# A change to a kernel

A Trainium2 kernel in raw Bass. Each change is traced through the code before it is run; then its result is given, and at the end why.

## The inputs

From the reference program:

~~~python
kernel_name = 'mk_lm_tower_d1_tok_ids512_r4_755688'
~~~

The reference program's inputs, by name, type and shape:

~~~text
x: int32 [32, 512]
L0_tok_pos_table: float32 [512, 128]
L0_tok_nest_table: float32 [16, 128]
L0_tok_seg_table: float32 [8, 128]
L0_tok_W: float32 [384, 128]
L0_attn_qkv_w: float32 [384, 128]
L0_attn_qkv_b: float32 [384]
L0_attn_out_w: float32 [128, 128]
L0_attn_out_b: float32 [128]
L0_ffn_gate_w: float32 [4, 128]
L0_ffn_thr_w: float32 [1, 128]
L0_ffn_fc1_w: float32 [4, 128, 128]
L0_ffn_lora_A: float32 [4, 128, 16]
L0_ffn_lora_B: float32 [4, 16, 128]
L0_ffn_fc2_w: float32 [4, 128, 128]
~~~

## The kernel

This version passes the check below. Parts that the changes do not touch are left out, as marked.

~~~python
from contextlib import ExitStack
import concourse.bass as bass
from concourse import mybir
ALU = mybir.AluOpType
ACT = mybir.ActivationFunctionType
AX = mybir.AxisListType
F32 = mybir.dt.float32
BF16 = mybir.dt.bfloat16
I32 = mybir.dt.int32
P = 128
NSEQ, S = 32, 512
NT = S // P
NH, HC = 8, 16
NE, NR = 4, 16
Q = 32
NNEST, NSEG = 16, 8
SEGROW = 64
HOT = 96
STK = 6 * HC
KROWS = STK + 3 * NH
SLOTS = 16
WREP = 1
TILES = NH * NT
MSTART = 8
RING, MIX = 3, 4
U = 4
HB, H2 = 5, 2
PE_ORDER = [("max", 0), ("scores", 0), ("product", 0), ("scores", 1), ("max", 1), ("values", 0)]
PRODUCTS = [
    ("project", -2), ("v", 3), ("q", 3), ("low", -3), ("k", 3), ("xn2T", -2), ("out", -3), ("gates", -2),
    ("turn_gates", -2), ("fc1_0", -2), ("fc1_1", -2), ("embed", 4), ("mT", 1), ("fc1_2", -2), ("fc1_3", -2), ("none", None),
]
BESIDE = {3: 3, 7: 7, 11: 12}
ACT_WORK = [
    (2, 1, "v", 3, 0), (4, 0, "ctx", -1, 1), (5, 1, "qk", 3, 0), (5, 2, "xn2T", -2, 0), (6, 2, "qk", 3, 1),
    (8, 0, "gates", -2, 0), (9, 0, "gate_exp", -2, 0), (9, 1, "relu", -2, 0), (10, 1, "relu", -2, 1),
    (12, 0, "mT", 1, 0), (12, 0, "ctx", 0, 0), (12, 1, "wT", -2, 0), (13, 1, "relu", -2, 2), (14, 1, "relu", -2, 3),
]
DVE_WORK = [
    (0, 1, "add_attention", -2, 0), (1, 0, "stats2", -2, 0), (1, 1, "stats2", -2, 1), (2, 0, "moments2", -2, 0),
    (2, 1, "add_qk", 3, 0), (4, 0, "weigh", -3, 0), (5, 0, "add_qk", 3, 1), (6, 1, "finish", -3, 0), (7, 1, "invert_den", -1, 0),
    (8, 1, "gate", -2, 0), (9, 1, "gate", -2, 1), (9, 2, "hot", 4, 0), (10, 0, "gate", -2, 2), (10, 0, "gate", -2, 3),
    (11, 1, "add_pos", 4, 0), (12, 0, "stats1", 4, 0), (12, 1, "stats1", 4, 1), (13, 0, "moments1", 4, 0),
]
POOL_WORK = [
    ("add_bias", 3, 0), ("rstd2", -2, 0), ("norm2", -2, 0), ("scale", 3, 0), ("scale", 3, 1),
    ("second", 3, 0), ("residual", 3, 0), ("third", 3, 0), ("second", 3, 1), ("residual", 3, 1), ("third", 3, 1),
    ("v", 3, 0), ("normalise", -1, 0), ("rstd1", 4, 0),
]
SP_WORK = [
    ("ids", 4, 0), ("den_out", -1, 1), ("den_in", -1, 0), ("piece", 3, (0, 0)), ("piece", 3, (0, 1)),
    ("out", -3, 0), ("rden_out", -1, 0), ("piece", 3, (0, 2)), ("piece", 3, (1, 0)), ("rden_in", -1, 0),
    ("piece", 3, (1, 1)), ("piece", 3, (1, 2)), ("den_out", 0, 0), ("max_in", 1, 0), ("weights_out", -2, 0),
    ("rstd_out", 4, 0), ("weights_in", -2, 0), ("rstd_in", 4, 0), ("stack", 3, 0), ("stack", 3, 1),
]
EPS = 1e-5
QSCALE = HC ** -0.5
STACK = [(0, 0, 3), (3 * HC, 1, 2), (5 * HC, 2, 1)]
def tower(nc, x, posT, catT, consts, ident, tokW, qkvT, qkb, bv, ob, woT, wo_q, gateT, fc1T, loA, loBT, fc2T, out):
    ids_dram = nc.dram_tensor("ids_dram", (NSEQ, 2, S), BF16, kind="Internal").ap()
    stack_dram = nc.dram_tensor("stack_dram", (2, HC, 3, NH, S), BF16, kind="Internal").ap()
    den_dram = nc.dram_tensor("den_dram", (NH, S), F32, kind="Internal").ap()
    rden_dram = nc.dram_tensor("rden_dram", (2, 4, 2, S), F32, kind="Internal").ap()
    rstd_dram = nc.dram_tensor("rstd_dram", (S,), F32, kind="Internal").ap()
    w_dram = nc.dram_tensor("w_dram", (NE, WREP, S), F32, kind="Internal").ap()
    with ExitStack() as ctx:
        def sb(name, shape, dt=F32):
            return ctx.enter_context(nc.sbuf_tensor(name, shape, dt))
        def sem(name):
            return ctx.enter_context(nc.semaphore(name))
        sc = ctx.enter_context(nc.psum_tensor("sc", [P, RING, S], F32))
        pv = ctx.enter_context(nc.psum_tensor("pv", [P, S], F32))
        mix = ctx.enter_context(nc.psum_tensor("mix", [P, MIX, S], F32))
        def aux(name, n=NT):
            bank = mix[:, (3 * [p for p, _ in PRODUCTS].index(name) + 1) % MIX]
            return bank if n == 1 else bank.rearrange("p (j n) -> p j n", j=n)
        def max_bank(m):
            return mix[:, (3 * ((MSTART + m // 2) % SLOTS) + 2 * (m % 2)) % MIX]
# ... lines 79 to 83 left out
        id32 = sb("id32", [P, P])
# ... lines 85 to 103 left out
        minus_half = sb("minus_half", [P, NT])
        eps_sb = sb("eps_sb", [P, NT])
        after = sb("after", [P, 1])
# ... lines 107 to 109 left out
        tab = [probs[0:HOT, 5, 0, :], probs[0:HOT, 5, 1, :], probs[0:HOT, 7, 0, :], probs[0:HOT, 7, 1, :]]
        tab16 = probs[0:HOT, 3, 1, :].bitcast(BF16).rearrange("p (i n) -> p i n", i=2)
        ids_b = sb("ids_b", [HOT, S], BF16)
        onehot = sb("onehot", [HOT, S], BF16)
        h_sb = sb("h_sb", [P, NT, P])
        hb_sb = sb("hb_sb", [P, HB, NT, P])
        bn1 = sb("bn1", [P, NT, 6])
        mv1 = sb("mv1", [P, NT, 2])
        ve1 = sb("ve1", [P, NT])
        rstd1 = sb("rstd1", [P, NT])
        rstdb = sb("rstdb", [P, S])
        v32 = sb("v32", [P, NT, NH, HC])
        qk32 = sb("qk32", [P, 2, S])
        qkr = sb("qkr", [P, 2, S])
        pieces = sb("pieces", [P, 2, 3, S], BF16)
        vals = sb("vals", [P, U, NT, NH, Q])
        qstk = sb("qstk", [P, U, NH, S], BF16)
        kstk = sb("kstk", [P, U, NH, S], BF16)
        negmax = sb("negmax", [P, NH, NT])
        mres = sb("mres", [P, NT, NH])
        mpc = sb("mpc", [P, NT, 3, NH], BF16)
        mT = sb("mT", [3 * NH, S], BF16)
# ... lines 132 to 139 left out
        mv2 = sb("mv2", [P, NT, 2])
        ve2 = sb("ve2", [P, NT])
        rstd2 = sb("rstd2", [P, NT])
        xn2 = sb("xn2", [P, NT, P])
        xn2T = sb("xn2T", [P, S])
# ... lines 145 to 148 left out
        gden = sb("gden", [P, NT, 2])
        grec = sb("grec", [P, NT, 2])
        gsm = sb("gsm", [P, NT, NE])
        gad = sb("gad", [P, NT, NE])
        gsel = sb("gsel", [P, NT, NE])
        wsum = sb("wsum", [P, NT])
        wsafe = sb("wsafe", [P, NT])
        wrec = sb("wrec", [P, NT])
        wts = sb("wts", [P, 2 * NT, NE])
        wT = sb("wT", [NT * NE, P])
        wrow = sb("wrow", [P, S])
        hid = sb("hid", [P, NE, S])
        low = sb("low", [P, S])
        centre = hid[:, 0, 384:512]
        qkvT_sb = hid[:, 0, 0:384].rearrange("p (i n) -> p i n", i=3)
        qkvC = hid[:, 1, 0:384].rearrange("p (i n) -> p i n", i=3)
        posWT = hid[:, 2, :]
        catWT = hid[:, 3, 0:HOT]
        out_sb = sb("out_sb", [P, NT, P])
# ... lines 168 to 176 left out
        s_table = sem("s_table")
        s_idsout = sem("s_idsout")
        s_const = sem("s_const")
        s_pconst = sem("s_pconst")
        s_ids = sem("s_ids")
        s_hot = sem("s_hot")
        s_embmm, s_h, s_hb = sem("s_embmm"), sem("s_h"), sem("s_hb")
        s_bn1, s_mv1, s_ve1, s_rstd1 = (sem(n) for n in ("s_bn1", "s_mv1", "s_ve1", "s_rstd1"))
        s_rstdout, s_rstdin = sem("s_rstdout"), sem("s_rstdin")
        s_centre, s_foldmm, s_fold, s_fold2mm, s_pos = (sem(n) for n in ("s_centre", "s_foldmm", "s_fold", "s_fold2mm", "s_pos"))
        s_raw, s_scaled = sem("s_raw"), sem("s_scaled")
        s_v32, s_vpos = sem("s_v32"), sem("s_vpos")
        s_qmm, s_kmm, s_vmm = sem("s_qmm"), sem("s_kmm"), sem("s_vmm")
        s_qk32 = sem("s_qk32")
        s_v = sem("s_v")
        s_pc0, s_res0, s_pc1, s_pc2 = sem("s_pc0"), sem("s_res0"), sem("s_pc1"), sem("s_pc2")
        s_pcout = [sem(f"s_pcout{a}") for a in "qk"]
        s_stk = [sem(f"s_stk{a}") for a in "qk"]
        s_mxmm, s_max = sem("s_mxmm"), sem("s_max")
# ... lines 196 to 203 left out
        s_bn2, s_mv2, s_ve2, s_rstd2, s_xn2 = sem("s_bn2"), sem("s_mv2"), sem("s_ve2"), sem("s_rstd2"), sem("s_xn2")
# ... lines 205 to 210 left out
        s_wTmm, s_wT, s_wout, s_win = sem("s_wTmm"), sem("s_wT"), sem("s_wout"), sem("s_win")
        s_fc1mm, s_hid = sem("s_fc1mm"), sem("s_hid")
        s_lomm, s_low = sem("s_lomm"), sem("s_low")
        s_outmm, s_out, s_store = sem("s_outmm"), sem("s_out"), sem("s_store")
        def upto(eng, s, b, per=1, k=None):
            k = per if k is None else k
            if isinstance(b, int):
                value = min(per * b + k, per * NSEQ)
                if value > 0:
                    eng.wait_ge(s, value)
            else:
                eng.wait_ge(s, b * per + k)
        def ring_free(eng, s, b, i):
            upto(eng, s, b, TILES, i - RING + 1 if i >= RING else min(i - 1, 0))
        def runs(b):
            return not isinstance(b, int) or 0 <= b < NSEQ
        def steps(eng, step):
            for t in range(-4, NSEQ + 3):
                step(t, t % U)
        block = ctx.enter_context(nc.Block())
        @block.sync
        def _(sp):
            sp.dma_start(xi, x).then_inc(s_x, 16)
            for dst, src in [(posT_sb, posT), (tokW_sb[:], tokW), (catT_sb[:], catT), (const_sb[:], consts), (id32[:], ident)]:
                sp.dma_start(dst, src).then_inc(s_emb_w, 16)
            sp.wait_ge(s_idset, 2)
            sp.dma_start(ids_dram, ids_sb[:]).then_inc(s_idsout, 16)
# ... lines 238 to 241 left out
            def load_ids(b):
                upto(sp, s_hot, b - 1)
                sp.dma_start(ids_b[0:SEGROW, :], ids_dram[b, 0].partition_broadcast(SEGROW)).then_inc(s_ids, 16)
                sp.dma_start(ids_b[SEGROW:HOT, :], ids_dram[b, 1].partition_broadcast(HOT - SEGROW)).then_inc(s_ids, 16)
            def store_piece(b, side, p):
                upto(sp, (s_pc0, s_pc1, s_pc2)[p], b, 2, side + 1)
                if p == 0:
                    upto(sp, s_stk[side], b - 1, 48)
                sp.dma_start(stack_dram[side, :, p].rearrange("c h s -> h c s"),
                             pieces[:, side, p, :]).then_inc(s_pcout[side], 16)
            def load_qstack(b, u):
                upto(sp, s_pcout[0], b, 48)
                upto(sp, s_score, b - U, TILES)
                for row, p, n in STACK:
                    sp.dma_start(qstk[row:row + n * HC, u, :, :],
                                 stack_dram[0, :, p].unsqueeze(1).broadcast_to([HC, n, NH, S])).then_inc(s_stk[0], 16)
            def load_kstack(b, u):
                upto(sp, s_pcout[1], b, 48)
                upto(sp, s_score, b - U, TILES)
                for row, _, n in STACK:
                    sp.dma_start(kstk[row:row + n * HC, u, :, :], stack_dram[1, :, 0:n]).then_inc(s_stk[1], 16)
            def store_den(b, g, u):
                upto(sp, s_ctx, b, 2, g + 1)
                upto(sp, s_denin, b - 1, 16)
                row = (HC, 0)[g]
                sp.dma_start(den_dram[4 * g:4 * g + 4], ctx_sb[row:P:Q, u % 2, g, :]).then_inc(s_denout, 16)
            def store_weights(b):
                upto(sp, s_wT, b)
                upto(sp, s_win, b - 1, 16)
                for r in range(WREP):
                    sp.dma_start(w_dram[:, r].rearrange("e (j n) -> j e n", n=P), wT[:]).then_inc(s_wout, 16)
            def load_max(b, u):
                upto(sp, s_mT, b)
                sp.dma_start(qstk[STK:KROWS, u, :, :],
                             mT[:].unsqueeze(1).broadcast_to([3 * NH, NH, S])).then_inc(s_mrow, 16)
            def load_den(b):
                upto(sp, s_denout, b, 32)
                upto(sp, s_rden, b - 1)
                sp.dma_start(den[:], den_dram.rearrange("h (k s) -> (h k) s", s=Q)).then_inc(s_denin, 16)
            def store_rden(b):
                for g in range(2):
                    upto(sp, s_rdin[g], b - 1, 16)
                upto(sp, s_rden, b)
                for g in range(2):
                    sp.dma_start(rden_dram[g, :, g].rearrange("q (k s) -> q k s", s=Q),
                                 rden[64 * g:64 * g + 64, :]).then_inc(s_rdout, 16)
            def load_rden(b):
                for g in range(2):
                    upto(sp, s_ctxh, b - 1, 2, g + 1)
                    if g == 0:
                        upto(sp, s_rdout, b, 32)
                    sp.dma_start(rdenb[:, g, :],
                                 rden_dram[g].rearrange("q a s -> (q a) s").unsqueeze(1).broadcast_to([8, HC, S])
                                 ).then_inc(s_rdin[g], 16)
            def store_rstd(b):
                upto(sp, s_rstd1, b)
                upto(sp, s_rstdin, b - 1, 16)
                sp.dma_start(rstd_dram.rearrange("(j p) -> p j", p=P), rstd1[:],
                             allow_slow_non_contiguous=True).then_inc(s_rstdout, 16)
            def load_rstd(b):
                upto(sp, s_scaled, b - 1, 2)
                upto(sp, s_rstdout, b, 16)
                sp.dma_start(rstdb[:], rstd_dram.partition_broadcast(P)).then_inc(s_rstdin, 16)
            def load_weights(b):
                upto(sp, s_low, b - 1)
                upto(sp, s_wout, b, 16 * WREP)
                sp.dma_start(wrow[:], w_dram.rearrange("e r s -> (e r) s").unsqueeze(1).broadcast_to([NE * WREP, Q // WREP, S])
                             ).then_inc(s_win, 16)
            def store_out(b):
                upto(sp, s_out, b)
                sp.dma_start(out[b].rearrange("(j p) d -> p j d", p=P), out_sb[:]).then_inc(s_store, 16)
            work = {
# ... lines 314 to 327 left out
            def step(t, u):
                for name, ahead, part in SP_WORK:
                    if runs(t + ahead):
                        work[name](t + ahead, (u + ahead) % U, part)
            nc.disable_value_cache = True
            steps(sp, step)
            nc.disable_value_cache = False
            sp.wait_ge(s_store, 16 * NSEQ)
        @block.gpsimd
        def _(pool):
            for v in range(U):
                pool.memset(vals[:, v, :, 0:4, HC:Q], 1.0).then_inc(s_pconst, 1)
                pool.memset(vals[:, v, :, 4:NH, 0:HC], 1.0).then_inc(s_pconst, 1)
            def rstd(b, mv, ve, rs, s_mv, s_ve, s_rs):
                upto(pool, s_mv, b, NT)
                pool.tensor_tensor(ve[:], mv[:, :, 1], eps_sb[:], ALU.add).then_inc(s_ve, 1)
                upto(pool, s_ve, b)
                pool.tensor_tensor(rs[:], ve[:], minus_half[:], ALU.pow).then_inc(s_rs, 1)
            def rstd_first(b):
                upto(pool, s_v, b - 1, 2)
                upto(pool, s_rstdout, b - 1, 16)
                rstd(b, mv1, ve1, rstd1, s_mv1, s_ve1, s_rstd1)
            def rstd_second(b):
                upto(pool, s_xn2, b - 1)
                rstd(b, mv2, ve2, rstd2, s_mv2, s_ve2, s_rstd2)
            def add_bias(b, u):
                upto(pool, s_h, b)
                upto(pool, s_h2, b - HB)
                pool.tensor_tensor(hb_sb[:, b % HB], h_sb[:], obias[:].unsqueeze(1).broadcast_to([P, NT, P]),
                                   ALU.add).then_inc(s_hb, 1)
            def residual(b, side):
                upto(pool, s_pc0, b, 2, side + 1)
                pool.tensor_tensor(qkr[:, side, :], qk32[:, side, :], pieces[:, side, 0, :],
                                   ALU.subtract).then_inc(s_res0, 1)
            def second(b, side):
                upto(pool, s_pc0, b, 2, side + 1)
                upto(pool, s_pcout[side], b - 1, 48)
                pool.tensor_tensor(pieces[:, side, 1, :], qk32[:, side, :], pieces[:, side, 0, :],
                                   ALU.subtract).then_inc(s_pc1, 1)
            def norm2(b, u):
                upto(pool, s_mv2, b, NT)
                upto(pool, s_xn2Tmm, b - 1)
                pool.tensor_tensor(xn2[:], h2[:, b % H2], mv2[:, :, 0:1].broadcast_to([P, NT, P]),
                                   ALU.subtract).then_inc(s_hc2, 1)
                upto(pool, s_rstd2, b)
                upto(pool, s_hc2, b)
                pool.tensor_tensor(xn2[:], xn2[:], rstd2[:].unsqueeze(2).broadcast_to([P, NT, P]),
                                   ALU.mult).then_inc(s_xn2, 1)
            def third(b, side):
                upto(pool, s_pc1, b, 2, side + 1)
                upto(pool, s_res0, b, 2, side + 1)
                upto(pool, s_pcout[side], b - 1, 48)
                pool.tensor_tensor(pieces[:, side, 2, :], qkr[:, side, :], pieces[:, side, 1, :],
                                   ALU.subtract).then_inc(s_pc2, 1)
            def scale(b, side):
                upto(pool, s_rstdin, b, 16)
                upto(pool, s_raw, b, 2, side + 1)
                pool.tensor_tensor(qk32[:, side, :], qk32[:, side, :], rstdb[:], ALU.mult).then_inc(s_scaled, 1)
            def value(b, u):
                upto(pool, s_v32, b)
                pool.tensor_tensor(v32[:], v32[:], posV[:].rearrange("p j (h c) -> p j h c", h=NH),
                                   ALU.add).then_inc(s_vpos, 1)
                upto(pool, s_vpos, b)
                upto(pool, s_rstd1, b)
                upto(pool, s_pv, b - U, 8)
                for g, col in ((0, 0), (1, HC)):
                    pool.tensor_tensor(vals[:, u, :, 4 * g:4 * g + 4, col:col + HC], v32[:, :, 4 * g:4 * g + 4],
                                       rstd1[:].unsqueeze(2).unsqueeze(3).broadcast_to([P, NT, 4, HC]),
                                       ALU.mult).then_inc(s_v, 1)
            def normalise(b, u):
                for g in range(2):
                    upto(pool, s_rdin[g], b, 16)
                    pool.tensor_tensor(ctxh[:, g, :], ctx_sb[:, u % 2, g, :], rdenb[:, g, :],
                                       ALU.mult).then_inc(s_ctxh, 1)
                upto(pool, s_ctxh, b, 2)
                upto(pool, s_projmm, b - 1)
                pool.tensor_tensor(ctxn[:], ctxh[:, 0, :], ctxh[:, 1, :], ALU.add).then_inc(s_ctxn, 1)
# ... lines 405 to 419 left out
            def step(t, u):
                for name, ahead, part in POOL_WORK:
                    if runs(t + ahead):
                        work[name](t + ahead, (u + ahead) % U, part)
            steps(pool, step)
        @block.scalar
        def _(act):
# ... lines 427 to 434 left out
            act.wait_ge(s_foldmm, 1)
            act.copy(posWT, sc[:, 0]).then_inc(s_fold, 1)
            act.wait_ge(s_foldmm, 2)
            act.copy(catWT, sc[:, 1, 0:HOT]).then_inc(s_fold, 1)
            act.wait_ge(s_foldmm, 3)
            act.mul(qkvC[:, 0], sc[:, 2, 0:P], QSCALE).then_inc(s_fold, 1)
            act.copy(qkvC[:, 1:3], sc[:, 2, P:3 * P].rearrange("p (i n) -> p i n", i=2)).then_inc(s_fold, 1)
            for side in range(2):
                act.wait_ge(s_fold2mm, 2 + side)
                act.copy(posQK[:, side, :], sc[:, 1 + side]).then_inc(s_pos, 1)
            act.wait_ge(s_fold2mm, 4)
            act.copy(posV[:], mix[:, 3].rearrange("p (j n) -> p j n", j=NT)).then_inc(s_pos, 1)
            act.wait_ge(s_const, 4)
            for u in range(1, U):
                act.dma_start(kstk[STK:KROWS, u, :, :], kstk[STK:KROWS, 0, :, :]).then_inc(s_heads, 16)
            def exp(b, i):
                c = i // 2
                upto(act, s_score, b, TILES, i + 1)
                if i % 8 == 0:
                    upto(act, s_pv, b, 8, 2 * (c // 4) - 2)
                act.activation(probs[:, c % 8, i % 2], sc[:, i % RING], ACT.Exp).then_inc(s_exp, 1)
            def copy_qk(b, side):
                upto(act, s_scaled, b, 2, side + 1)
                act.activation(qk32[:, side, :], qk32[:, side, :], ACT.Identity,
                               bias=(qb_sb[:], qkb_sb[:, 1:2])[side]).then_inc(s_qk32, 1)
                upto(act, s_qk32, b, 2, side + 1)
                upto(act, s_pcout[side], b - 1, 48)
                act.copy(pieces[:, side, 0, :], qk32[:, side, :]).then_inc(s_pc0, 1)
            def copy_v(b):
                upto(act, s_vmm, b)
                upto(act, s_v, b - 1, 2)
                act.copy(v32[:], aux("v", 1).rearrange("p (j h c) -> p j h c", j=NT, h=NH)).then_inc(s_v32, 1)
            def copy_mT(b):
                upto(act, s_mTmm, b)
                upto(act, s_mrow, b - 1, 16)
                act.copy(mT[:], aux("mT", 1)[0:3 * NH]).then_inc(s_mT, 1)
            def copy_ctx(b, g, u):
                upto(act, s_pv, b, 8, 4 * g + 4)
                upto(act, s_ctxh, b - 2, 2, g + 1)
                upto(act, s_denout, b - 2, 32)
                act.copy(ctx_sb[:, u % 2, g, :], pv[:]).then_inc(s_ctx, 1)
            def copy_xn2T(b):
                upto(act, s_xn2Tmm, b)
                upto(act, s_fc1mm, b - 1, NE)
                act.copy(xn2T[:], aux("xn2T", 1)).then_inc(s_xn2T, 1)
            def copy_gates(b):
                upto(act, s_gatmm, b)
                upto(act, s_turnmm, b - 1)
                act.copy(gat[:], aux("gates", 1)[:, 0:P]).then_inc(s_gat, 1)
            def gate_exp(b):
                upto(act, s_gate, b, 13, 3)
                upto(act, s_gate, b - 1, 13, 7)
                act.activation(lexp[:], lsub[:], ACT.Exp).then_inc(s_gexp, 1)
            def copy_wT(b):
                upto(act, s_wTmm, b)
                upto(act, s_wout, b - 1, 16 * WREP)
                act.copy(wT[:], aux("mT", 1)[Q:Q + NT * NE, 0:P]).then_inc(s_wT, 1)
            def relu(b, e):
                upto(act, s_fc1mm, b, NE, e + 1)
                upto(act, s_lomm, b - 1)
                act.activation(hid[:, e, :], aux(f"fc1_{e}", 1), ACT.Relu).then_inc(s_hid, 1)
            work = {
                "qk": lambda b, u, side: copy_qk(b, side),
                "v": lambda b, u, _: copy_v(b),
                "xn2T": lambda b, u, _: copy_xn2T(b),
                "relu": lambda b, u, e: relu(b, e),
                "wT": lambda b, u, _: copy_wT(b),
                "mT": lambda b, u, _: copy_mT(b),
                "ctx": lambda b, u, g: copy_ctx(b, g, u),
                "gates": lambda b, u, _: copy_gates(b),
                "gate_exp": lambda b, u, _: gate_exp(b),
            }
            def step(t, u):
                for c in range(SLOTS):
                    for place in range(3):
                        for name, ahead, part in [w[2:] for w in ACT_WORK if w[:2] == (c, place)]:
                            if runs(t + ahead):
                                work[name](t + ahead, (u + ahead) % U, part)
                        if place < 2 and runs(t):
                            exp(t, 2 * c + place)
            steps(act, step)
        @block.tensor
        def _(pe):
# ... lines 518 to 521 left out
            pe.matmul(mix[0:SEGROW, 1, 0:P], catT_sb[:, 0:SEGROW], tokW_sb[:, 1, :], start=True, stop=True)
            pe.matmul(mix[SEGROW:HOT, 1, 0:P], catT_sb[:, SEGROW:HOT], tokW_sb[:, 2, :], start=True, stop=True).then_inc(s_setmm, 1)
            pe.matmul(sc[:, 0], tokW_sb[:, 0, :], posT_sb, start=True, stop=True).then_inc(s_foldmm, 1)
            pe.matmul(sc[:, 1, 0:SEGROW], tokW_sb[:, 1, :], catT_sb[:, 0:SEGROW], start=True, stop=True)
            pe.matmul(sc[:, 1, SEGROW:HOT], tokW_sb[:, 2, :], catT_sb[:, SEGROW:HOT], start=True, stop=True).then_inc(s_foldmm, 1)
            pe.wait_ge(s_w, 16 * 11)
            pe.wait_ge(s_centre, 1)
            pe.matmul(sc[:, 2, 0:3 * P], centre, qkvT_sb.rearrange("p i n -> p (i n)"), start=True, stop=True).then_inc(s_foldmm, 1)
            for e in range(NE):
                mm = pe.matmul(mix[Q * e:Q * e + Q, 2, 0:P], loBT_sb[:, e, :], fc2T_sb[:, e, :], start=True, stop=True)
            mm.then_inc(s_setmm, 1)
            pe.matmul(pv[:, 0:P], bv_sb[:].broadcast_to([P, P]), woT_sb[:], start=True, stop=False)
            pe.wait_ge(s_const, 1)
            pe.matmul(pv[:, 0:P], ones_sb[:], ob_sb[:], start=False, stop=True).then_inc(s_setmm, 1)
            pe.wait_ge(s_fold, 4)
            pe.matmul(sc[0:HOT, 0, 0:3 * P], catWT, qkvC.rearrange("p i n -> p (i n)"), start=True, stop=True).then_inc(s_fold2mm, 1)
            for side in range(2):
                pe.matmul(sc[:, 1 + side], qkvC[:, side], posWT, start=True, stop=True).then_inc(s_fold2mm, 1)
            for j in range(NT):
                mm = pe.matmul(mix[:, 3, j * P:(j + 1) * P], posWT[:, j * P:(j + 1) * P], qkvC[:, 2], start=True, stop=True)
# ... lines 542 to 547 left out
            def scores_T(b, i, u):
                c, g = i // 2, i // 16
                half, h = c // 4 % 2, 4 * g + c % 4
                j = 2 * half + i % 2
                if i == 0:
                    upto(pe, s_mrow, b, 16)
                if i == 0 and isinstance(b, int) and b == 0:
                    pe.wait_ge(s_const, 4)
                    pe.wait_ge(s_heads, 16 * (U - 1))
                ring_free(pe, s_exp, b, i)
                pe.matmul(sc[:, i % RING, :], kstk[0:KROWS, u, h, j * P:(j + 1) * P],
                          qstk[0:KROWS, u, h, :], start=True, stop=True).then_inc(s_score, 1)
            def values(b, r, jj, u):
                g, half = r // 2, r % 2
                if r == 0 and jj == 0:
                    upto(pe, s_v, b, 2)
                if jj == 0:
                    upto(pe, s_exp, b, TILES, 8 * r + 8)
                    if half == 0:
                        upto(pe, s_ctx, b, 2, g)
                for i in range(4):
                    mm = pe.matmul(pv[Q * i:Q * i + Q, :], vals[:, u, 2 * half + jj, 4 * g + i, :],
                                   probs[:, 4 * (r % 2) + i, jj, :],
                                   start=(half == 0 and jj == 0), stop=(half == 1 and jj == 1))
                mm.then_inc(s_pv, 1)
            def scores(b, m, u):
                h, j = m // NT, m % NT
                if m == 0:
                    for side in range(2):
                        upto(pe, s_stk[side], b, 48)
                pe.matmul(max_bank(m), qstk[0:STK, u, h, j * P:(j + 1) * P],
                          kstk[0:STK, u, h, :], start=True, stop=True).then_inc(s_mxmm, 1)
            def embed(b):
                upto(pe, s_hot, b)
                for j in range(NT):
                    mm = pe.matmul(aux("embed")[:, j, :], onehot[:, j * P:(j + 1) * P], table[:, 0], start=True, stop=True)
                mm.then_inc(s_embmm, 1)
            def turn(b, name, src, ready, n_ready, signal):
                upto(pe, ready, b, n_ready)
                for j in range(NT):
                    mm = pe.transpose(aux(name)[:, j, :], src[:, j, :], id32[:])
                mm.then_inc(signal, 1)
            def qk(b, side):
                upto(pe, s_hot, b)
                pe.matmul(aux("qk"[side], 1), table[:, 1 + side], onehot[:], start=True, stop=True).then_inc((s_qmm, s_kmm)[side], 1)
            def v(b):
                upto(pe, s_hot, b)
                for j in range(NT):
                    mm = pe.matmul(aux("v")[:, j, :], onehot[:, j * P:(j + 1) * P], table[:, 3], start=True, stop=True)
                mm.then_inc(s_vmm, 1)
            def turn_max(b):
                upto(pe, s_mp, b, 4)
                for j in range(NT):
                    mm = pe.matmul(aux("mT")[0:3 * NH, j, :], mpc[:, j].rearrange("p a h -> p (a h)"), id16[:],
                                   start=True, stop=True)
                mm.then_inc(s_mTmm, 1)
            def project(b):
                upto(pe, s_ctxn, b)
                for j in range(NT):
                    mm = pe.matmul(aux("project")[:, j, :], ctxn[:, j * P:(j + 1) * P], wo_q_sb[:], start=True, stop=True)
                mm.then_inc(s_projmm, 1)
            def gates(b):
                upto(pe, s_xn2T, b)
                for j in range(NT):
                    mm = pe.matmul(aux("gates", 1)[Q * j:Q * j + Q, 0:P], gateT_sb[:], xn2T[:, j * P:(j + 1) * P],
                                   start=True, stop=True)
                mm.then_inc(s_gatmm, 1)
            def turn_gates(b):
                upto(pe, s_gat, b)
                pe.transpose(aux("turn_gates", 1)[:, 0:P], gat[:], id32[:]).then_inc(s_turnmm, 1)
            def fc1(b, e):
                upto(pe, s_xn2T, b)
                pe.matmul(aux(f"fc1_{e}", 1), fc1T_sb[:, e, :], xn2T[:], start=True, stop=True).then_inc(s_fc1mm, 1)
            def low_rank(b):
                upto(pe, s_hid, b, NE)
                for e in range(NE):
                    mm = pe.matmul(aux("low", 1)[Q * e:Q * e + Q], loA_sb[:, e, :], hid[:, e, :], start=True, stop=True)
                mm.then_inc(s_lomm, 1)
            def turn_weights(b):
                upto(pe, s_gate, b, 13)
                pe.matmul(aux("mT", 1)[Q:2 * Q, 0:P], wts[:].rearrange("p j e -> p (j e)"), id32[:],
                          start=True, stop=True).then_inc(s_wTmm, 1)
            def experts_out(b):
                upto(pe, s_low, b)
                for j in range(NT):
                    mm = pe.matmul(aux("out")[:, j, :], low[:, j * P:(j + 1) * P], exp_w[:], start=True, stop=True)
                mm.then_inc(s_outmm, 1)
            products = {
                "q": (lambda b: qk(b, 0), (s_raw, 2, 1)),
                "k": (lambda b: qk(b, 1), (s_raw, 2, 2)),
                "v": (v, (s_v32, 1, 1)),
                "xn2T": (lambda b: turn(b, "xn2T", xn2, s_xn2, 1, s_xn2Tmm), (s_xn2T, 1, 1)),
# ... lines 640 to 648 left out
                "project": (project, (s_h2, 1, 1)),
                "out": (experts_out, (s_out, 1, 1)),
            }
            def mix_user(t, n):
                t, c, kind = t + n // (3 * SLOTS), n // 3 % SLOTS, n % 3
                if kind == 1:
                    name, ahead = PRODUCTS[c]
                    if name == "none":
                        return -1, (s_h, 1, 1)
                    if name == "mT" and runs(t - 2):
                        return t - 2, (s_wT, 1, 1)
                    return t + ahead, products[name][1]
                return t + (2 if c >= MSTART else 1), (s_max, TILES, 2 * ((c - MSTART) % SLOTS) + kind // 2 + 1)
            def mix_free(t, n):
                for before in range(n - MIX, -6 * SLOTS, -MIX):
                    b, (read, per, k) = mix_user(t, before)
                    if runs(b):
                        upto(pe, read, b, per, k)
                        return
            def row_tile(t, u, c, i):
                ahead = 2 if c >= MSTART else 1
                if runs(t + ahead):
                    mix_free(t, 3 * c + 2 * i)
                    scores(t + ahead, 2 * ((c - MSTART) % SLOTS) + i, (u + ahead) % U)
            def product(t, c):
                name, ahead = PRODUCTS[c]
                if name == "none":
                    return
                if runs(t + ahead):
                    mix_free(t, 3 * c + 1)
                    products[name][0](t + ahead)
                if name == "mT" and runs(t - 2):
                    if not runs(t + ahead):
                        mix_free(t, 3 * c + 1)
                    turn_weights(t - 2)
            def step(t, u):
                for c in range(SLOTS):
                    for what, i in PE_ORDER:
                        beside = BESIDE.get(c) if what == "values" else None
                        if beside is not None:
                            product(t, beside)
                        if what == "scores" and runs(t):
                            scores_T(t, 2 * c + i, u)
                        if what == "max":
                            row_tile(t, u, c, i)
                        if what == "product" and c not in BESIDE.values():
                            product(t, c)
                        if what == "values" and c % 2 == 1:
                            r, jj = c // 4 - 1, c // 2 % 2
                            if r >= 0 and runs(t):
                                values(t, r, jj, u)
                            if r < 0 and runs(t - 1):
                                values(t - 1, 3, jj, (u - 1) % U)
            nc.disable_value_cache = True
            steps(pe, step)
            nc.disable_value_cache = False
        @block.vector
        def _(dve):
            n_set = [0]
            def link(ins):
                n_set[0] += 1
                ins.then_inc(s_set, 1)
                dve.wait_ge(s_set, n_set[0])
# ... lines 712 to 731 left out
            dve.wait_ge(s_emb_w, 16 * 5)
            dve.tensor_copy(id16[:], id32[:]).then_inc(s_const, 1)
            dve.tensor_scalar(centre, id32[:], -1.0 / P, None, ALU.add).then_inc(s_centre, 1)
            dve.memset(eps_sb[:], EPS)
            dve.memset(minus_half[:], -0.5).then_inc(s_const, 1)
            dve.wait_ge(s_setmm, 1)
            dve.tensor_copy(posW[:], mix[:, 0].rearrange("p (j n) -> p j n", j=NT)).then_inc(s_setcp, 1)
# ... lines 739 to 751 left out
            link(dve.tensor_scalar(tab[3], tab16[:, 0, :], const_sb[0:HOT, 1:2], None, ALU.mult))
            link(dve.scalar_tensor_tensor(tab[0], tab16[:, 1, :], const_sb[0:HOT, 2:3], tab[3], ALU.mult, ALU.add))
            dve.scalar_tensor_tensor(table[:].rearrange("p i n -> p (i n)"), tab[2], const_sb[0:HOT, 3:4], tab[0],
                                     ALU.mult, ALU.add).then_inc(s_table, 1)
            dve.tensor_copy(kstk[STK:KROWS, 0, :, :],
                            const_sb[STK:KROWS, 4:4 + NH].unsqueeze(2).broadcast_to([3 * NH, NH, S])).then_inc(s_const, 1)
            def hot(b):
                upto(dve, s_ids, b, 32)
                upto(dve, s_embmm, b - 1)
                upto(dve, s_kmm, b - 1)
                dve.tensor_scalar(onehot[:], ids_b[:], const_sb[0:HOT, 0:1], None, ALU.is_equal).then_inc(s_hot, 1)
            def add_pos(b):
                upto(dve, s_embmm, b)
                upto(dve, s_hb, b - 1)
                upto(dve, s_bn1, b - 1, NT)
                dve.tensor_tensor(h_sb[:], aux("embed"), posW[:], ALU.add).then_inc(s_h, 1)
            def add_qk(b, side):
                upto(dve, (s_qmm, s_kmm)[side], b)
                upto(dve, s_pc1, b - 1, 2, side + 1)
                upto(dve, s_res0, b - 1, 2, side + 1)
                dve.tensor_tensor(qk32[:, side, :], aux("qk"[side], 1), posQK[:, side, :], ALU.add).then_inc(s_raw, 1)
            def stats(b, src, bn, s_src, s_bn, half):
                upto(dve, s_src, b)
                for j in (2 * half, 2 * half + 1):
                    dve.bn_stats(bn[:, j, :], src[:, j, :]).then_inc(s_bn, 1)
            def moments(b, bn, mv, s_bn, s_mv):
                upto(dve, s_bn, b, NT)
                dve.memset(after[:], 0.0)
                for j in range(NT):
                    dve.bn_aggr(mv[:, j, :], bn[:, j, :]).then_inc(s_mv, 1)
            def row_max(b, m):
                upto(dve, s_mxmm, b, 32, m + 1)
                dve.tensor_reduce(negmax[:, m // NT, m % NT:m % NT + 1], max_bank(m), AX.X, ALU.max,
                                  negate=True).then_inc(s_max, 1)
            def cut_max(b):
                nm = negmax[:].rearrange("p h j -> p j h")
                upto(dve, s_max, b, 32)
                upto(dve, s_mTmm, b - 1)
                dve.tensor_copy(mpc[:, :, 0, :], nm).then_inc(s_mp, 1)
                upto(dve, s_mp, b, 4, 1)
                dve.tensor_tensor(mres[:], nm, mpc[:, :, 0, :], ALU.subtract).then_inc(s_mp, 1)
                upto(dve, s_mp, b, 4, 2)
                dve.tensor_copy(mpc[:, :, 1, :], mres[:]).then_inc(s_mp, 1)
                upto(dve, s_mp, b, 4, 3)
                dve.tensor_tensor(mpc[:, :, 2, :], mres[:], mpc[:, :, 1, :], ALU.subtract).then_inc(s_mp, 1)
            def invert_den(b):
                upto(dve, s_denin, b, 16)
                upto(dve, s_rdout, b - 1, 16)
                dve.reciprocal(rden[:], den[:]).then_inc(s_rden, 1)
            def add_attention(b, u):
                upto(dve, s_projmm, b)
                upto(dve, s_hb, b)
                upto(dve, s_hc2, b - H2)
                dve.tensor_tensor(h2[:, b % H2], aux("project"), hb_sb[:, b % HB], ALU.add).then_inc(s_h2, 1)
            def gate_first(b):
                upto(dve, s_turnmm, b)
                logit = aux("turn_gates", 1)[:, 0:P].rearrange("p (j q) -> p j q", q=Q)
                dve.tensor_reduce(lmax[:], logit[:, :, 0:NE], AX.X, ALU.max).then_inc(s_gate, 1)
                dve.tensor_scalar(lsub[:, :, NE:NE + 1], logit[:, :, NE:NE + 1], -1.0, 87.0,
                                  ALU.mult, ALU.min).then_inc(s_gate, 1)
                upto(dve, s_gate, b, 13, 1)
                dve.tensor_tensor(lsub[:, :, 0:NE], logit[:, :, 0:NE], lmax[:].unsqueeze(2).broadcast_to([P, NT, NE]),
                                  ALU.subtract).then_inc(s_gate, 1)
# ... lines 815 to 826 left out
            def gate_third(b):
                upto(dve, s_gate, b, 13, 8)
                dve.tensor_scalar(gsel[:], gad[:], 0.0, None, ALU.max).then_inc(s_gate, 1)
                upto(dve, s_gate, b, 13, 9)
                dve.tensor_reduce(wsum[:], gsel[:], AX.X, ALU.add).then_inc(s_gate, 1)
            def gate_fourth(b):
                upto(dve, s_gate, b, 13, 10)
                dve.scalar_tensor_tensor(wsafe[:], wsum[:], 0.0, wsum[:], ALU.is_equal, ALU.add).then_inc(s_gate, 1)
                upto(dve, s_gate, b, 13, 11)
                dve.reciprocal(wrec[:], wsafe[:]).then_inc(s_gate, 1)
                upto(dve, s_gate, b, 13, 12)
                upto(dve, s_wTmm, b - 1)
                dve.tensor_tensor(wts[:, 0:NT], gsel[:], wrec[:].unsqueeze(2).broadcast_to([P, NT, NE]),
                                  ALU.mult).then_inc(s_gate, 1)
            def weigh(b):
                upto(dve, s_lomm, b)
                upto(dve, s_win, b, 16)
                upto(dve, s_outmm, b - 1)
                dve.tensor_tensor(low[:], aux("low", 1), wrow[:], ALU.mult).then_inc(s_low, 1)
            def finish(b, u):
                upto(dve, s_outmm, b)
                upto(dve, s_store, b - 1, 16)
                dve.tensor_tensor(out_sb[:], aux("out"), h2[:, b % H2], ALU.add).then_inc(s_out, 1)
            def tile_max(t, c, i):
                ahead = 2 if c >= MSTART else 1
                if runs(t + ahead):
                    row_max(t + ahead, 2 * ((c - MSTART) % SLOTS) + i)
# ... lines 854 to 867 left out
            def step(t, u):
                for c in range(SLOTS):
                    if c == MSTART and runs(t + 1):
                        cut_max(t + 1)
                    for place in range(3):
                        for name, ahead, part in [w[2:] for w in DVE_WORK if w[:2] == (c, place)]:
                            if runs(t + ahead):
                                work[name](t + ahead, (u + ahead) % U, part)
                        if place < 2:
                            tile_max(t, c, place)
            steps(dve, step)
_INS = ["x", "posT", "catT", "consts", "ident", "tokW", "qkvT", "qkb", "bv", "ob", "woT", "wo_q", "gateT", "fc1T",
        "loA", "loBT", "fc2T"]
def kernel(**inputs):
# ... lines 882 to 920 left out
    args = [nc.dram_tensor(f"in_{k}", arrays[f"in_{k}"].shape, mybir.dt.from_np(arrays[f"in_{k}"].dtype),
                           kind="ExternalInput").ap() for k in _INS]
    args.append(nc.dram_tensor("out", (NSEQ, S, P), F32, kind="ExternalOutput").ap())
# ... lines 924 to 927 left out
~~~

## The check

Each version is built for the chip and then run in the instruction-level simulator with its race detector on. The run must end, and the outputs must be finite and agree with the reference within bounds. A version can fail by a data race, a semaphore race, a deadlock, NaN or inf, wrong values, a read of memory that it has not written, or a refusal by the build. The simulator fills memory that was never written with NaN and refuses most reads of bytes that still belong to an earlier tile.

## Change 1, to the kernel above

~~~diff
--- before.py
+++ after.py
@@ -27,31 +27,33 @@
 HB, H2 = 5, 2
 PE_ORDER = [("max", 0), ("scores", 0), ("product", 0), ("scores", 1), ("max", 1), ("values", 0)]
 PRODUCTS = [
-    ("project", -2), ("v", 3), ("q", 3), ("low", -3), ("k", 3), ("xn2T", -2), ("out", -3), ("gates", -2),
-    ("turn_gates", -2), ("fc1_0", -2), ("fc1_1", -2), ("embed", 4), ("mT", 1), ("fc1_2", -2), ("fc1_3", -2), ("none", None),
+    ("project", -2), ("embed", 4), ("fc1_3", -3), ("low", -3), ("none", None), ("xn2T", -2), ("out", -3), ("gates", -2),
+    ("turn_gates", -2), ("q", 4), ("fc1_0", -2), ("mT", 1), ("fc1_1", -2), ("k", 4), ("fc1_2", -2), ("v", 4),
 ]
-BESIDE = {3: 3, 7: 7, 11: 12}
+BESIDE = (3, 7, 11)
 ACT_WORK = [
-    (2, 1, "v", 3, 0), (4, 0, "ctx", -1, 1), (5, 1, "qk", 3, 0), (5, 2, "xn2T", -2, 0), (6, 2, "qk", 3, 1),
-    (8, 0, "gates", -2, 0), (9, 0, "gate_exp", -2, 0), (9, 1, "relu", -2, 0), (10, 1, "relu", -2, 1),
-    (12, 0, "mT", 1, 0), (12, 0, "ctx", 0, 0), (12, 1, "wT", -2, 0), (13, 1, "relu", -2, 2), (14, 1, "relu", -2, 3),
+    (1, 2, "qk", 3, 0), (2, 2, "relu", -3, 3), (3, 1, "qk", 3, 1), (4, 0, "ctx", -1, 1), (5, 2, "xn2T", -2, 0),
+    (8, 0, "gates", -2, 0), (9, 0, "gate_exp", -2, 0), (10, 1, "relu", -2, 0),
+    (12, 0, "mT", 1, 0), (12, 0, "ctx", 0, 0), (12, 1, "wT", -2, 0), (12, 1, "rT", 4, 0), (13, 0, "relu", -2, 1),
+    (14, 1, "relu", -2, 2), (15, 2, "v", 4, 0),
 ]
 DVE_WORK = [
     (0, 1, "add_attention", -2, 0), (1, 0, "stats2", -2, 0), (1, 1, "stats2", -2, 1), (2, 0, "moments2", -2, 0),
-    (2, 1, "add_qk", 3, 0), (4, 0, "weigh", -3, 0), (5, 0, "add_qk", 3, 1), (6, 1, "finish", -3, 0), (7, 1, "invert_den", -1, 0),
-    (8, 1, "gate", -2, 0), (9, 1, "gate", -2, 1), (9, 2, "hot", 4, 0), (10, 0, "gate", -2, 2), (10, 0, "gate", -2, 3),
-    (11, 1, "add_pos", 4, 0), (12, 0, "stats1", 4, 0), (12, 1, "stats1", 4, 1), (13, 0, "moments1", 4, 0),
+    (2, 1, "add_pos", 4, 0), (3, 0, "stats1", 4, 0), (3, 1, "stats1", 4, 1), (4, 0, "weigh", -3, 0),
+    (5, 0, "moments1", 4, 0), (6, 1, "finish", -3, 0), (7, 1, "invert_den", -1, 0),
+    (8, 1, "gate", -2, 0), (9, 1, "gate", -2, 1), (10, 0, "gate", -2, 2), (10, 0, "gate", -2, 3),
+    (11, 0, "add_qk", 4, 0), (14, 0, "add_qk", 4, 1), (15, 2, "hot", 5, 0),
 ]
 POOL_WORK = [
-    ("add_bias", 3, 0), ("rstd2", -2, 0), ("norm2", -2, 0), ("scale", 3, 0), ("scale", 3, 1),
-    ("second", 3, 0), ("residual", 3, 0), ("third", 3, 0), ("second", 3, 1), ("residual", 3, 1), ("third", 3, 1),
-    ("v", 3, 0), ("normalise", -1, 0), ("rstd1", 4, 0),
+    ("scale", 3, 0), ("add_bias", 3, 0), ("scale", 3, 1), ("rstd2", -2, 0), ("norm2", -2, 0),
+    ("second", 3, 0), ("residual", 3, 0), ("third", 3, 0), ("rstd1", 4, 0),
+    ("second", 3, 1), ("residual", 3, 1), ("third", 3, 1), ("normalise", -1, 0), ("v", 3, 0),
 ]
 SP_WORK = [
-    ("ids", 4, 0), ("den_out", -1, 1), ("den_in", -1, 0), ("piece", 3, (0, 0)), ("piece", 3, (0, 1)),
-    ("out", -3, 0), ("rden_out", -1, 0), ("piece", 3, (0, 2)), ("piece", 3, (1, 0)), ("rden_in", -1, 0),
-    ("piece", 3, (1, 1)), ("piece", 3, (1, 2)), ("den_out", 0, 0), ("max_in", 1, 0), ("weights_out", -2, 0),
-    ("rstd_out", 4, 0), ("weights_in", -2, 0), ("rstd_in", 4, 0), ("stack", 3, 0), ("stack", 3, 1),
+    ("ids", 5, 0), ("piece", 3, (0, 0)), ("piece", 3, (1, 0)), ("den_out", -1, 1), ("piece", 3, (0, 1)), ("den_in", -1, 0),
+    ("piece", 3, (0, 2)), ("out", -3, 0), ("piece", 3, (1, 1)), ("rden_out", -1, 0), ("piece", 3, (1, 2)),
+    ("rden_in", -1, 0), ("den_out", 0, 0), ("max_in", 1, 0), ("weights_out", -2, 0), ("rstd_out", 4, 0),
+    ("weights_in", -2, 0), ("rstd_in", 4, 0), ("stack", 3, 0), ("stack", 3, 1),
 ]
 EPS = 1e-5
 QSCALE = HC ** -0.5
@@ -61,7 +63,7 @@
     stack_dram = nc.dram_tensor("stack_dram", (2, HC, 3, NH, S), BF16, kind="Internal").ap()
     den_dram = nc.dram_tensor("den_dram", (NH, S), F32, kind="Internal").ap()
     rden_dram = nc.dram_tensor("rden_dram", (2, 4, 2, S), F32, kind="Internal").ap()
-    rstd_dram = nc.dram_tensor("rstd_dram", (S,), F32, kind="Internal").ap()
+    rstd_dram = nc.dram_tensor("rstd_dram", (NT, P), F32, kind="Internal").ap()
     w_dram = nc.dram_tensor("w_dram", (NE, WREP, S), F32, kind="Internal").ap()
     with ExitStack() as ctx:
         def sb(name, shape, dt=F32):
@@ -116,7 +118,7 @@
         bn1 = sb("bn1", [P, NT, 6])
         mv1 = sb("mv1", [P, NT, 2])
         ve1 = sb("ve1", [P, NT])
-        rstd1 = sb("rstd1", [P, NT])
+        rstd1 = sb("rstd1", [P, 2, NT])
         rstdb = sb("rstdb", [P, S])
         v32 = sb("v32", [P, NT, NH, HC])
         qk32 = sb("qk32", [P, 2, S])
@@ -155,7 +157,8 @@
         wsafe = sb("wsafe", [P, NT])
         wrec = sb("wrec", [P, NT])
         wts = sb("wts", [P, 2 * NT, NE])
-        wT = sb("wT", [NT * NE, P])
+        turned = sb("turned", [Q + NT, P])
+        wT, rT = turned[0:NT * NE, :], turned[Q:Q + NT, :]
         wrow = sb("wrow", [P, S])
         hid = sb("hid", [P, NE, S])
         low = sb("low", [P, S])
@@ -183,6 +186,7 @@
         s_embmm, s_h, s_hb = sem("s_embmm"), sem("s_h"), sem("s_hb")
         s_bn1, s_mv1, s_ve1, s_rstd1 = (sem(n) for n in ("s_bn1", "s_mv1", "s_ve1", "s_rstd1"))
         s_rstdout, s_rstdin = sem("s_rstdout"), sem("s_rstdin")
+        s_rTmm, s_rT = sem("s_rTmm"), sem("s_rT")
         s_centre, s_foldmm, s_fold, s_fold2mm, s_pos = (sem(n) for n in ("s_centre", "s_foldmm", "s_fold", "s_fold2mm", "s_pos"))
         s_raw, s_scaled = sem("s_raw"), sem("s_scaled")
         s_v32, s_vpos = sem("s_v32"), sem("s_vpos")
@@ -225,7 +229,7 @@
         def runs(b):
             return not isinstance(b, int) or 0 <= b < NSEQ
         def steps(eng, step):
-            for t in range(-4, NSEQ + 3):
+            for t in range(-5, NSEQ + 3):
                 step(t, t % U)
         block = ctx.enter_context(nc.Block())
         @block.sync
@@ -269,7 +273,7 @@
                 upto(sp, s_wT, b)
                 upto(sp, s_win, b - 1, 16)
                 for r in range(WREP):
-                    sp.dma_start(w_dram[:, r].rearrange("e (j n) -> j e n", n=P), wT[:]).then_inc(s_wout, 16)
+                    sp.dma_start(w_dram[:, r].rearrange("e (j n) -> j e n", n=P), wT).then_inc(s_wout, 16)
             def load_max(b, u):
                 upto(sp, s_mT, b)
                 sp.dma_start(qstk[STK:KROWS, u, :, :],
@@ -294,14 +298,13 @@
                                  rden_dram[g].rearrange("q a s -> (q a) s").unsqueeze(1).broadcast_to([8, HC, S])
                                  ).then_inc(s_rdin[g], 16)
             def store_rstd(b):
-                upto(sp, s_rstd1, b)
+                upto(sp, s_rT, b)
                 upto(sp, s_rstdin, b - 1, 16)
-                sp.dma_start(rstd_dram.rearrange("(j p) -> p j", p=P), rstd1[:],
-                             allow_slow_non_contiguous=True).then_inc(s_rstdout, 16)
+                sp.dma_start(rstd_dram, rT).then_inc(s_rstdout, 16)
             def load_rstd(b):
                 upto(sp, s_scaled, b - 1, 2)
                 upto(sp, s_rstdout, b, 16)
-                sp.dma_start(rstdb[:], rstd_dram.partition_broadcast(P)).then_inc(s_rstdin, 16)
+                sp.dma_start(rstdb[:], rstd_dram.rearrange("j p -> (j p)").partition_broadcast(P)).then_inc(s_rstdin, 16)
             def load_weights(b):
                 upto(sp, s_low, b - 1)
                 upto(sp, s_wout, b, 16 * WREP)
@@ -342,14 +345,14 @@
                 upto(pool, s_mv, b, NT)
                 pool.tensor_tensor(ve[:], mv[:, :, 1], eps_sb[:], ALU.add).then_inc(s_ve, 1)
                 upto(pool, s_ve, b)
-                pool.tensor_tensor(rs[:], ve[:], minus_half[:], ALU.pow).then_inc(s_rs, 1)
+                pool.tensor_tensor(rs, ve[:], minus_half[:], ALU.pow).then_inc(s_rs, 1)
             def rstd_first(b):
-                upto(pool, s_v, b - 1, 2)
-                upto(pool, s_rstdout, b - 1, 16)
-                rstd(b, mv1, ve1, rstd1, s_mv1, s_ve1, s_rstd1)
+                upto(pool, s_v, b - 2, 2)
+                upto(pool, s_rTmm, b - 2)
+                rstd(b, mv1, ve1, rstd1[:, b % 2], s_mv1, s_ve1, s_rstd1)
             def rstd_second(b):
                 upto(pool, s_xn2, b - 1)
-                rstd(b, mv2, ve2, rstd2, s_mv2, s_ve2, s_rstd2)
+                rstd(b, mv2, ve2, rstd2[:], s_mv2, s_ve2, s_rstd2)
             def add_bias(b, u):
                 upto(pool, s_h, b)
                 upto(pool, s_h2, b - HB)
@@ -392,7 +395,7 @@
                 upto(pool, s_pv, b - U, 8)
                 for g, col in ((0, 0), (1, HC)):
                     pool.tensor_tensor(vals[:, u, :, 4 * g:4 * g + 4, col:col + HC], v32[:, :, 4 * g:4 * g + 4],
-                                       rstd1[:].unsqueeze(2).unsqueeze(3).broadcast_to([P, NT, 4, HC]),
+                                       rstd1[:, b % 2].unsqueeze(2).unsqueeze(3).broadcast_to([P, NT, 4, HC]),
                                        ALU.mult).then_inc(s_v, 1)
             def normalise(b, u):
                 for g in range(2):
@@ -488,7 +491,11 @@
             def copy_wT(b):
                 upto(act, s_wTmm, b)
                 upto(act, s_wout, b - 1, 16 * WREP)
-                act.copy(wT[:], aux("mT", 1)[Q:Q + NT * NE, 0:P]).then_inc(s_wT, 1)
+                act.copy(wT, aux("mT", 1)[Q:Q + NT * NE, 0:P]).then_inc(s_wT, 1)
+            def copy_rT(b):
+                upto(act, s_rTmm, b)
+                upto(act, s_rstdout, b - 1, 16)
+                act.copy(rT, aux("mT", 1)[2 * Q:2 * Q + NT, 0:P]).then_inc(s_rT, 1)
             def relu(b, e):
                 upto(act, s_fc1mm, b, NE, e + 1)
                 upto(act, s_lomm, b - 1)
@@ -499,6 +506,7 @@
                 "xn2T": lambda b, u, _: copy_xn2T(b),
                 "relu": lambda b, u, e: relu(b, e),
                 "wT": lambda b, u, _: copy_wT(b),
+                "rT": lambda b, u, _: copy_rT(b),
                 "mT": lambda b, u, _: copy_mT(b),
                 "ctx": lambda b, u, g: copy_ctx(b, g, u),
                 "gates": lambda b, u, _: copy_gates(b),
@@ -627,6 +635,10 @@
                 upto(pe, s_gate, b, 13)
                 pe.matmul(aux("mT", 1)[Q:2 * Q, 0:P], wts[:].rearrange("p j e -> p (j e)"), id32[:],
                           start=True, stop=True).then_inc(s_wTmm, 1)
+            def turn_rstd(b):
+                upto(pe, s_rstd1, b)
+                pe.matmul(aux("mT", 1)[2 * Q:2 * Q + NT, 0:P], rstd1[:, b % 2], id32[:],
+                          start=True, stop=True).then_inc(s_rTmm, 1)
             def experts_out(b):
                 upto(pe, s_low, b)
                 for j in range(NT):
@@ -655,6 +667,8 @@
                     name, ahead = PRODUCTS[c]
                     if name == "none":
                         return -1, (s_h, 1, 1)
+                    if name == "mT" and runs(t + 4):
+                        return t + 4, (s_rT, 1, 1)
                     if name == "mT" and runs(t - 2):
                         return t - 2, (s_wT, 1, 1)
                     return t + ahead, products[name][1]
@@ -674,24 +688,28 @@
                 name, ahead = PRODUCTS[c]
                 if name == "none":
                     return
-                if runs(t + ahead):
+                if name == "mT":
+                    if runs(t + 1) or runs(t - 2) or runs(t + 4):
+                        mix_free(t, 3 * c + 1)
+                    if runs(t + 1):
+                        turn_max(t + 1)
+                    if runs(t - 2):
+                        turn_weights(t - 2)
+                    if runs(t + 4):
+                        turn_rstd(t + 4)
+                elif runs(t + ahead):
                     mix_free(t, 3 * c + 1)
                     products[name][0](t + ahead)
-                if name == "mT" and runs(t - 2):
-                    if not runs(t + ahead):
-                        mix_free(t, 3 * c + 1)
-                    turn_weights(t - 2)
             def step(t, u):
                 for c in range(SLOTS):
                     for what, i in PE_ORDER:
-                        beside = BESIDE.get(c) if what == "values" else None
-                        if beside is not None:
-                            product(t, beside)
+                        if what == "values" and c in BESIDE:
+                            product(t, c)
                         if what == "scores" and runs(t):
                             scores_T(t, 2 * c + i, u)
                         if what == "max":
                             row_tile(t, u, c, i)
-                        if what == "product" and c not in BESIDE.values():
+                        if what == "product" and c not in BESIDE:
                             product(t, c)
                         if what == "values" and c % 2 == 1:
                             r, jj = c // 4 - 1, c // 2 % 2
@@ -758,7 +776,7 @@
             def hot(b):
                 upto(dve, s_ids, b, 32)
                 upto(dve, s_embmm, b - 1)
-                upto(dve, s_kmm, b - 1)
+                upto(dve, s_vmm, b - 1)
                 dve.tensor_scalar(onehot[:], ids_b[:], const_sb[0:HOT, 0:1], None, ALU.is_equal).then_inc(s_hot, 1)
             def add_pos(b):
                 upto(dve, s_embmm, b)
~~~

### Trace

1. The diff in order.
- `PRODUCTS` moves: embed to slot 1, fc1_3 to slot 2 for sequence -3, q to 9, mT to 11, fc1_1 to 12, k to 13, fc1_2 to 14, v to 15; q, k and v now run 4 ahead. Every `aux` bank follows its index.
- `BESIDE` becomes the tuple (3, 7, 11).
- `ACT_WORK`, `DVE_WORK`, `POOL_WORK` and `SP_WORK` are reordered; ACT gains `rT`; `hot` and `ids` run 5 ahead.
- `rstd_dram` becomes (NT, P); `rstd1` becomes [P, 2, NT]; `turned` [36, P] holds `wT` and `rT`.
- New semaphores `s_rTmm`, `s_rT`; steps start at -5.
- `store_rstd`, `load_rstd`, `rstd`, `rstd_first`, `rstd_second` and `value` follow the new shapes.
- `copy_rT` and `turn_rstd` are new; `mix_user` and `product` handle three users of the mT bank.
- `hot` waits on `s_vmm` in place of `s_kmm`.

2. Loop bounds. At t = -5, `ids` and `hot` handle b = 0, with u = 3 and (3 + 5) % 4 = 0, as wanted. At t = 34, fc1_3, relu 3, low and out handle b = 31. Every offset from -3 to 5 gets its first and last trip.

3. `onehot`. `hot(b)` sits at t = b-5, slot 15, place 2. Its last readers for b-1 are embed (slot 1), q (9), k (13) and v (15) of that step. Is q or k left out by waiting only on `s_embmm` and `s_vmm`? The Trainium skill's TensorE page says that matmuls start and complete in program order, so `upto(dve, s_vmm, b - 1)` covers all four.

4. The transposed rstd. `turn_rstd` has a stationary [128, 4], a moving [128, 128] and output partitions 64 to 67, one quadrant with column tile 64. `copy_rT` reads those partitions and writes SBUF partitions 32 to 35, on ScalarE, which may do both. The store reads `rT` after `s_rT`. DRAM row j column p flattens to j*128 + p, the order that the old rearrangement gave.

5. Two `rstd1` slots. The slot is reused by b and b-2. `upto(pool, s_v, b - 2, 2)` and `upto(pool, s_rTmm, b - 2)` hold the write until the value products and the turn of b-2 have read it. `rstd1(b)` precedes `v(b-1)` in Pool order, and the other slot holds b-1. This closes.

6. The shared mT bank. Index 11 gives (34) % 4 = 2. The three users write partitions 0:24, 32:64 and 64:68, in three quadrants. `start=True` in one quadrant does not clear bits in another. ACT copies in the order mT, wT, rT in slot 12, so `s_rT` at release implies the two earlier copies on a FIFO engine. When t+4 does not run, `s_wT` is used, and then the plain mT release.

7. fc1_3 for -3. It reads `xn2T` of b at t = b+3, slot 2. The overwrite for b+1 is at slot 5 of that step and waits `upto(act, s_fc1mm, b - 1, NE)`. low(b) follows at slot 3, with relu 3 at (2, 2). The order of `s_fc1mm` stays 0, 1, 2, 3 per sequence. Closed.

8. Bank release against the place of the reader. A product in slot c has n = 3c+1, and the next user of its bank is n+4 = 3(c+1)+2: the second max tile of slot c+1. So a DVE reader must be issued before `tile_max(t, c+1, 1)`, that is, at (c+1, 1) or earlier. Does every moved DVE reader keep this?
- embed, c = 1: the limit is (2, 1); `add_pos` is at (2, 1), ahead of that place's max. It holds.
- k, c = 13: the limit is (14, 1); `add_qk` side 1 is at (14, 0). It holds.
- low, c = 3: `weigh` at (4, 0). out, c = 6: `finish` at (6, 1), within the limit (7, 1). project, c = 0: `add_attention` at (0, 1). turn_gates, c = 8: the first `gate` part is at (8, 1), with `gate_second` partly left out.
- q, c = 9: the limit is (10, 1), yet the table has `(11, 0, "add_qk", 4, 0)`. This one is late.

9. The q case with numbers, at t = -2.
- PE at slot 9: `product` runs q for b = t+4 = 2, in bank (3*9+1) % 4 = 0.
- PE at slot 10, max 1: `row_tile(-2, u, 10, 1)` has ahead = 2, so b = 0 runs, and it calls `mix_free(-2, 32)`. `before` is 28; `mix_user(-2, 28)` gives c = 9, kind 1, name q, b = 2, release `(s_raw, 2, 1)`. The wait is `s_raw` >= 2*2+1 = 5.
- The only increments of `s_raw` are `add_qk(b, 0)` and `add_qk(b, 1)`, both on DVE. Steps -4 and -3 issue those for b = 0 and 1, giving 4. The fifth is `add_qk(2, 0)` in step -2 at (11, 0).
- DVE at slot 10, place 1: `tile_max(-2, 10, 1)` calls `row_max(0, 5)`, since m = 2*((10-8) % 16)+1 = 5. It waits `upto(dve, s_mxmm, 0, 32, 6)`, that is 6.
- `s_mxmm` at that point: slots 8 and 9 give m = 0 to 3, slot 10 first tile gives m = 4, so 5. The sixth is the matmul that stands behind PE's wait for `s_raw` >= 5.

10. Could anything else break the cycle? Could an increment come from another engine? Only `add_qk` carries `.then_inc(s_raw, 1)`. Could DVE pass its wait? The sequencer takes its stream in program order, and step runs place 1 of slot 10 before slot 11. Could `mix_free` skip the q user? `runs(2)` is true, so it takes the first candidate and returns. The physical bank agrees: `max_bank(5)` is (3*10+2) % 4 = 0, the q bank.

11. Earlier steps. At t = -4 and t = -3 slot 10 has b = t+2 = -2 and -1, so no max tile is issued and DVE reaches (11, 0) freely. The cycle is first met at t = -2. ACT readers (relu, gates, xn2T, v) are on another engine and are not held by DVE's max order in this way. For v, n = 46 and the next user is n = 50, slot 0 of the next step, tile 1; its copy at (15, 2) precedes anything it would wait for.

12. Weighing. The new turn of rstd, the two-slot `rstd1` and the shared mT bank close on printed waits. The q bank does not: PE waits in slot 10 for an `add_qk` that DVE places after the max tile that PE has yet to produce. The cycle is fixed by program order, so it occurs on every schedule, before any output exists. No build refusal or earlier race came up in the printed lines. The forecast is a deadlock between PE and DVE in step -2.

Verdict before the run: it deadlocks (chance of passing: 3 in 100).

### Result

The version deadlocked.

~~~text
DeadlockException: Deadlock detected!
simulate(): machine quiescent with 12 timeline(s) still parked — deadlock:
  Core 0: PE waits for DVE, DVE waits for PE.
  Core 0: PE is stuck at I-7789 (Matmult, kernel.py:586): s_raw (Sem131) is 4 and must be >= 5. DVE I-15655 (TensorTensor, kernel.py:790) would add 1, but comes 2 instructions after I-15651, where DVE is stuck; 59 more instructions would add to it.
  Core 0: DVE is stuck at I-15651 (TensorReduce, kernel.py:802): s_mxmm (Sem148) is 5 and must be >= 6. PE I-7789 (Matmult, kernel.py:586) would add 1, but PE is stuck at it; 1018 more instructions would add to it.
  Core 0: SP is stuck at I-120 (EventSemaphore, just before kernel.py:303): s_rT (Sem125) is 2 and must be >= 3. ACT I-3939 (TensorCopy, kernel.py:498) would add 1, but comes 1 instruction after I-3938, where ACT is stuck; 29 more instructions would add to it.
  Core 0: PL is stuck at I-2115 (EventSemaphore, just before kernel.py:388): s_rstdin (Sem123) is 32 and must be >= 48. SP I-124 (DMACopy, kernel.py:307) would add 16, but comes 3 instructions after I-120, where SP is stuck; 29 more instructions would add to it.
  Core 0: ACT is stuck at I-3938 (EventSemaphore, just before kernel.py:498): s_
~~~

## Trying a fix

Steps 8 and 9 found this fault: PE I-7789 waits for s_raw 5 (now 4), DVE I-15651 for s_mxmm 6 (now 5). With q kept in PE slot 9 and the banks unchanged, the repair must issue `add_qk` side 0 before the second max tile of slot 10; slot (10, 1) is the latest such place.

~~~diff
--- before.py
+++ after.py
@@ -43,5 +43,5 @@
     (5, 0, "moments1", 4, 0), (6, 1, "finish", -3, 0), (7, 1, "invert_den", -1, 0),
     (8, 1, "gate", -2, 0), (9, 1, "gate", -2, 1), (10, 0, "gate", -2, 2), (10, 0, "gate", -2, 3),
-    (11, 0, "add_qk", 4, 0), (14, 0, "add_qk", 4, 1), (15, 2, "hot", 5, 0),
+    (10, 1, "add_qk", 4, 0), (14, 0, "add_qk", 4, 1), (15, 2, "hot", 5, 0),
 ]
 POOL_WORK = [
~~~

At (10, 1) `add_qk` runs before `tile_max`, and its q product stands in PE slot 9. Its waits on `s_pc1` and `s_res0` for sequence t+3 need Pool work that depends on DVE only up to (2, 0) of that step. Counts and buffers stay the same. The other printed bank readers keep their limits. The risk left is a later fault in the new rstd turn, in the left-out lines, or a race that the deadlock hid. Chance of passing: 85 in 100.

The patched version passed the check.

The run confirms that the new row ends the cycle and that no later fault appears under this check; the patched version was not run on a chip. It cures the fault: q's bank is read before DVE waits for that bank's next user. It adds no wait and undoes no other part of the change. `add_qk` side 0 now stands ahead of one more max tile. No other printed place needs mending: side 1, at (14, 0), keeps its limit.

## Why change 1 failed

The deciding rule comes from `mix_free` and the order inside `step`: PE may not write a bank's next tile until the reader of its last product has signalled, so that reader must not stand behind a wait for that same tile in its own engine's order. Before the change q stood at slot 2 and its reader at (2, 1), which kept this order.

The Trainium skill calls VectorE's queue strict FIFO, keeps matmuls in program order, and names unsatisfiable semaphore waits as a cause of hangs, so a chip would hang too.

The trace in hindsight. The forecast of a deadlock was right. Steps 8 and 9 decided it, and both hold on the late q reader. The patched version differs in one table row, so its pass settles under this check the places that steps 3 to 7 closed: `onehot`, the turned rstd, the two `rstd1` slots, the shared mT bank and fc1_3. Step 8 calls `gate_second` partly left out, though no line of it is printed; the verdict did not rest on it.

To carry over. When a schedule table moves a product among shared PSUM banks, compute the bank's next user and check that the reader stands, in its own engine's order, before any wait on that user's result.
